# A change to a kernel

A Trainium2 kernel in Tile for eight cores. Each change is traced through the code before it is run; then its result is given, and at the end why.

## The inputs

From the reference program:

~~~python
kernel_name = 'mk_macaron_d1_jaxref_r2_a0cfcf'
_drawn_inputs = setup_float32
def setup_float32(seed: int=0):
    np.random.seed(seed)
    _w = jnp.asarray
    def _L0_attn_setup():
        import jax, jax.numpy as jnp
        import numpy as np
        import math
        B, T, E = (1, 1024, 512)
        H = 16
        D = E // H
        L = 64
        key = jax.random.key(0)
        ks = jax.random.split(key, 7)
        s = lambda fan: 1.0 / math.sqrt(fan)
        return {'hidden_states': jax.random.normal(ks[0], (B, T, E), dtype=jnp.float32), 'Wq': jax.random.normal(ks[1], (E, E), dtype=jnp.float32) * s(E), 'Wk_down': jax.random.normal(ks[2], (L, E), dtype=jnp.float32) * s(E), 'Wv_down': jax.random.normal(ks[3], (L, E), dtype=jnp.float32) * s(E), 'q_to_latent': jax.random.normal(ks[4], (H, D, L), dtype=jnp.float32) * s(D), 'v_up': jax.random.normal(ks[5], (H, L, D), dtype=jnp.float32) * s(L), 'Wout': jax.random.normal(ks[6], (E, E), dtype=jnp.float32) * s(E)}
    _L0_attn_in = _L0_attn_setup()
    def _L0_ffn_setup():
        import jax, jax.numpy as jnp
        import numpy as np
        CAPACITY_RATIO = 0.75
        key = jax.random.key(0)
        k1, k2, k3 = jax.random.split(key, 3)
        B, L, D = (4, 4096, 512)
        x = jax.random.normal(k1, (B, L, D), dtype=jnp.float32)
        w_router = jax.random.normal(k2, (D,), dtype=jnp.float32) * 0.02
        w_block = jax.random.normal(k3, (D, D), dtype=jnp.float32) * 0.02
        return {'x': x, 'w_router': w_router, 'w_block': w_block}
    _L0_ffn_in = _L0_ffn_setup()
    _d = {'L0_attn_hidden_states': _L0_attn_in['hidden_states'], 'L0_attn_Wq': _L0_attn_in['Wq'], 'L0_attn_Wk_down': _L0_attn_in['Wk_down'], 'L0_attn_Wv_down': _L0_attn_in['Wv_down'], 'L0_attn_q_to_latent': _L0_attn_in['q_to_latent'], 'L0_attn_v_up': _L0_attn_in['v_up'], 'L0_attn_Wout': _L0_attn_in['Wout'], 'L0_ffn_w_router': _L0_ffn_in['w_router'], 'L0_ffn_w_block': _L0_ffn_in['w_block']}
    _x0 = _d['L0_attn_hidden_states']
    _d['L0_attn_hidden_states'] = jax.random.normal(jax.random.fold_in(jax.random.key(0), 1), (8, 1024, 512), dtype=_x0.dtype)
    del _x0
    return _d
def setup_float32(seed=0):
    import zlib
    import numpy as np
    out = dict(_drawn_inputs(seed))
    spreads = {}
    factors = {}
    for name, (base, spread) in spreads.items():
        noise = np.random.default_rng([zlib.crc32(name.encode()), seed]).standard_normal(out[name].shape)
        drawn = base * np.exp(spread * noise) if base else spread * noise
        out[name] = jnp.asarray(drawn.astype(out[name].dtype))
    for name, factor in factors.items():
        out[name] = (out[name] * factor).astype(out[name].dtype)
    return out
def setup_inputs():
    return {k: jnp.asarray(v).astype(jnp.bfloat16) for k, v in setup_float32(0).items()}
~~~

## The kernel

This version passes the check below. Parts that the changes do not touch are left out, as marked.

~~~python
from concourse import bass, mybir
from concourse.libnrt import PhysicalAddress, get_dma_mask_from_physical, logical_to_physical_core_id
F = mybir.dt.float32
B = mybir.dt.bfloat16
AF = mybir.ActivationFunctionType
ALU = mybir.AluOpType
AX = mybir.AxisListType
PSUM = bass.MemoryType.PSUM
ET = mybir.EngineType
T, E, H, D, L = 1024, 512, 16, 32, 64
NT, KT_, NCH, CW = 8, 4, 4, 256
KSEL = 768
WARM0, WARM1 = 2.7, 4200
EPS = 1e-5
# ... lines 15 to 20 stand in the diff
POSTF = (642, 645, 646, 700)
class Sched:
    LAT = {"PE": 0.2, "ACT": 0.17, "DVE": 0.15, "POOL": 0.15, "SP": 2.2}
    SLOTS = {"ms": 2, "cx": 1, "lg3": 1, "lg2": 1, "s": 5}
    SWITCH = 0.108
    HOLD = {"PE": 0.25, "ACT": 0.6, "DVE": 0.8, "POOL": 0.6, "SP": 0.3}
    def __init__(self):
        self.ops, self.ready_keys, self.by_key = [], {}, {}
    def ext(self, key, t):
        self.ready_keys[key] = t
    phase = 0
    last = "lg_62"
    def op(self, eng, cost, fn, r=(), w=(), alloc=None, free=None, prio=0.0, mode=0, cols=0, ph=None):
        ph = self.phase if ph is None else ph
        r = list(r) + (["X"] if ph else []) + (["Y"] if ph == 2 else [])
        o = dict(eng=eng, ph=ph, cost=cost, fn=fn, r=list(r), w=list(w), alloc=alloc, free=list(free or ()), prio=prio, mode=mode, id=len(self.ops), cols=cols)
# ... lines 37 to 40 left out
    def run(self, dummy=None, warm=3900, between=None):
# ... lines 42 to 53 left out
        succ = [[] for _ in ops]
# ... lines 55 to 63 left out
        slots = {t: [0.0] * n for t, n in self.SLOTS.items()}
        pend_free = {f: len(v) for f, v in freers.items()}
        free_t = {}
        eng_t = {"PE": 0.0, "ACT": 0.0, "DVE": 0.0, "POOL": 0.0, "SP": 0.0}
        pe_mode = 0
        cand = {e: set() for e in eng_t}
        for o in ops:
            if nleft[o["id"]] == 0:
                cand[o["eng"]].add(o["id"])
# ... lines 73 to 76 left out
        while done < len(ops):
# ... lines 78 to 101 left out
            s, _, i = best
            o = ops[i]
            e = o["eng"]
# ... lines 105 to 141 left out
            for j in succ[i]:
                rt[j] = max(rt[j], end + (self.LAT[e] if ops[j]["eng"] != e else 0.13 if e == "DVE" else 0.0))
                nleft[j] -= 1
                if nleft[j] == 0:
                    cand[ops[j]["eng"]].add(j)
# ... lines 147 to 154 left out
class Now:
    def op(self, eng, cost, fn, **kw):
        fn()
def kernel(tc, ins, outs):
    nc = tc.nc
    V, S, G, PE, SP = nc.vector, nc.scalar, nc.gpsimd, nc.tensor, nc.sync
# ... lines 161 to 163 left out
    with tc.tile_pool(name="cst", bufs=1) as cst:
        wk_cm = tc.tile_pool(name="wk", bufs=2, reuse_waits="tile")
        wk = wk_cm.__enter__()
        psM_cm = tc.tile_pool(name="psM", bufs=1, space=PSUM, reuse_waits="tile")
        psM = psM_cm.__enter__()
        psS_cm = tc.tile_pool(name="psS", bufs=5, space=PSUM, reuse_waits="tile")
        ps = psS_cm.__enter__()
        su_cm = tc.tile_pool(name="su", bufs=1, reuse_waits="tile")
        su = su_cm.__enter__()
        x_sb = [su.tile([128, 2, E], B, name=f"x{i}") for i in range(4)]
        wcol = cst.tile([128, KT_, 2], B, name="wcol")
        S.dma_start(out=wcol[:, :, 0], in_=ins["L0_ffn_w_router"][:].rearrange("(k p) -> p k", p=128))
        for i in range(4):
            SP.dma_start(out=x_sb[i][:], in_=x_d[0, i * 256:(i + 1) * 256, :].rearrange("(a p) d -> p a d", p=128))
        wb = wk.tile([128, KT_, E], B, name="wb", tag="x2", bufs=2)
        SP.dma_start(out=wb[:], in_=ins["L0_ffn_w_block"][:, :].rearrange("(k p) e -> p k e", p=128))
        q2l = su.tile([128, 4, L], B, name="q2l")
        SP.dma_start(out=q2l[:], in_=ins["L0_attn_q_to_latent"][:, :, :].rearrange("h d l -> (h d) l").rearrange("(a p) l -> p a l", p=128))
        wo_n = su.tile([128, KT_, E], B, name="wo_n")
        wow = cst.tile([128, 4, 2], B, name="wow")
        xw = cst.tile([128, 2, 2], F, name="xw")
        nsw = cst.tile([128, 1], F, name="nsw")
        thr = [cst.tile([128, 2], F, name=f"thr{c}") for c in range(NCH - 1)]
        vup = cst.tile([128, H, D], B, name="vup")
        SP.dma_start(out=vup[64:128, :, :], in_=ins["L0_attn_v_up"][:, :, :].rearrange("h l d -> l h d"))
        wbc = cst.tile([128, E], B, name="wbc")
        SP.dma_start(out=wbc[:], in_=ins["L0_ffn_w_router"][:].unsqueeze(0).to_broadcast([128, E]))
        G.memset(wcol[:, :, 1], 1.0)
        mhalf = cst.tile([128, 8], F, name="mhalf")
        V.memset(mhalf[:], -0.5)
        ones = cst.tile([128, 128], B, name="ones")
        V.memset(ones[:], 1.0)
        ident = cst.tile([128, 128], B, name="ident")
        G.affine_select(out=ident[:], in_=ones[:], compare_op=ALU.is_equal, fill=0.0, base=0, pattern=[[-1, 128]], channel_multiplier=1)
        identf = cst.tile([128, 128], F, name="identf")
        G.tensor_copy(out=identf[:], in_=ident[:])
        tri = cst.tile([128, 128], B, name="tri")
        G.affine_select(out=tri[:], in_=ones[:], compare_op=ALU.is_gt, fill=0.0, base=0, pattern=[[1, 128]], channel_multiplier=-1)
# ... lines 202 to 204 left out
        V.memset(onem[:], 1.0 / E)
        dum = cst.tile([128, 1], F, name="dum")
        S.activation(out=dum[:], in_=mhalf[:, 0:1], func=AF.Gelu_apprx_tanh)
        wc = cst.tile([128, KT_, E], B, name="wc")
        wqT = cst.tile([128, KT_, E], B, name="wqT")
        wlT = cst.tile([128, KT_, 128], B, name="wlT")
        q2lT = cst.tile([64, 512], B, name="q2lT")
        woT = cst.tile([128, 4, E], B, name="woT")
        x1 = [cst.tile([128, E], F, name=f"x1_{i}") for i in range(NT)]
# ... lines 214 to 217 left out
        SP.dma_start(out=wo_n[:], in_=ins["L0_attn_Wout"][:, :].rearrange("(k p) d -> p k d", p=128))
        s1 = cst.tile([128, NT], F, name="s1")
        s2 = cst.tile([128, NT], F, name="s2")
        srow2 = cst.tile([128, T], F, name="srow2")
        Gb = [cst.tile([128, NT, CW], B, name=f"Gb{c}") for c in range(NCH)]
        Kc = [cst.tile([128, 4, CW], B, name=f"K{c}") for c in range(NCH)]
        Qc = [cst.tile([128, 4, CW], B, name=f"Q{c}") for c in range(NCH)]
        Vt = [cst.tile([128, H, 33], B, name=f"V{i}") for i in range(NT)]
        for i in range(NT):
            G.memset(Vt[i][:, :, 32:33], 1.0)
        yu = [cst.tile([128, 2, E], B, name=f"yu{c}") for c in range(NCH)]
        dl = [cst.tile([128, 2, E], B, name=f"dl{c}") for c in range(NCH)]
# ... lines 230 to 232 left out
        tiles = {}
        cxb = psM.tile([128, 512], F, name="cxb", tag="cx")
        cxv = cxb[:, 0:264].rearrange("p (a j d) -> p a j d", a=2, j=4)
        sc = Sched()
# ... lines 237 to 243 left out
        def evict(eng, out, in_):
            if eng == "ACT":
# ... lines 246 to 248 left out
        def ecost(eng, N):
            return aps(N) if eng == "ACT" else dps(N)
        def pt(pool, shape, dt, key, tag, bufs=None):
            kw = {} if bufs is None else {"bufs": bufs}
# ... lines 253 to 268 left out
        def wt(shape, dt, key, tag=None, bufs=None, pool=None):
            if key not in tiles:
                kw = {} if bufs is None else {"bufs": bufs}
                if tag is not None:
                    kw["tag"] = tag
                tiles[key] = (pool or wk).tile(shape, dt, name=key, **kw)
# ... lines 275 to 282 left out
        cms = su.tile([128, E], B, name="cms")
        xT = [wk.tile([128, 2, KT_, 128], B, name=f"xT{i}", tag="cn" if i < 3 else "gl", bufs=3 if i < 3 else 4) for i in range(4)]
        srow = su.tile([128, T], F, name="srow")
        for i in range(4):
            sc.ext(f"x{i}", 3.5 + 0.77 * i)
        for k, t in (("wb", 7.3), ("wlT", 9.6), ("wqT", 11.4), ("woT", 13.2), ("q2l", 8.0), ("vup", 9.0), ("wcol", 4.5), ("wo_n", 16.0)):
            sc.ext(k, t)
        def f():
            wu = pt(ps, [128, 512], F, "wu", "s")
            for r in range(27):
                PE.matmul(wu[:, 0:128], lhsT=ones[:], rhs=ones[:], start=True, stop=True)
            dm = cxb[:, 264:504]
            PE.matmul(dm, lhsT=zeros[:, 0:128], rhs=zeros[:], start=True, stop=True)
# ... lines 296 to 298 left out
        for i2 in range(4):
            def f(i2=i2):
                tp = pt(ps, [128, 2, KT_, 128], B, f"xtp{i2}", "s")
                for a in range(2):
                    for k in range(KT_):
                        PE.transpose(tp[:, a, k, :], x_sb[i2][:, a, k * 128:(k + 1) * 128], ident[:])
            sc.op("PE", 0.7, f, r=[f"x{i2}"], w=[f"xtp{i2}"], alloc=("s", f"xtp{i2}"), prio=-50 + i2)
            e = "ACT"
            def f(i2=i2, e=e):
                evict(e, xT[i2][:], tiles[f"xtp{i2}"][:])
            sc.op(e, ecost(e, 1024), f, r=[f"xtp{i2}"], w=[f"xT{i2}"], free=[f"xtp{i2}"], prio=-50 + i2)
            for a in range(2):
                i = i2 * 2 + a
                if i < NBN:
                    def f(i=i):
                        st = su.tile([128, 6], F, name=f"st1_{i}", tag="st", bufs=4)
                        V.bn_stats(out=st[:], in_=x_sb[i // 2][:, i % 2, :])
                        V.bn_aggr(out=mv[:, i, :], in_=st[:])
                    sc.op("DVE", 0.68, f, r=[f"x{i2}"], w=["mvA"], prio=-40 + i)
                else:
                    def f(i=i):
                        jk = su.tile([128, E], B, name=f"jk{i}", tag="jk", bufs=2)
                        S.activation(out=jk[:], in_=x_sb[i // 2][:, i % 2, :], func=AF.Square, accum_out=ssq[:, i:i + 1])
                    sc.op("ACT", 0.62, f, r=[f"x{i2}"], w=["ssq"], prio=-45 + i)
            def f(i2=i2):
                if i2 == 0:
                    scp_alloc()
                for a in range(2):
                    for k in range(KT_):
                        PE.matmul(tiles["scp"][:, i2 * 2 + a, :], lhsT=xT[i2][:, a, k, :], rhs=wcol[:, k, :], start=(k == 0), stop=(k == KT_ - 1))
            sc.op("PE", 0.3, f, r=[f"xT{i2}", "wcol"] + (["sc0"] if i2 else []), w=["scp"] + (["sc0"] if i2 == 0 else []), alloc=("cx", "scp") if i2 == 0 else None, prio=-60)
        def f():
            V.tensor_scalar(out=ve1[:, 0:NBN], in0=mv[:, 0:NBN, 1], scalar1=EPS, scalar2=None, op0=ALU.add)
        sc.op("DVE", 0.07, f, r=["mvA"], w=["ve1a"], prio=-30)
        def f():
            G.tensor_tensor(out=rstd1[:, 0:NBN], in0=ve1[:, 0:NBN], in1=mhalf[:, 0:NBN], op=ALU.pow)
        sc.op("POOL", 1.3, f, r=["ve1a"], w=["rstd1"], prio=-30)
        def f():
            swp = pt(psM, [128, 1], F, "swp", "ms", 2)
            for k in range(KT_):
                PE.matmul(swp[:], lhsT=wcol[:, k, 0:1].to_broadcast([128, 128]), rhs=ones[:, 0:1], start=(k == 0), stop=(k == KT_ - 1))
        sc.op("PE", 0.11, f, r=["wcol"], w=["swp"], alloc=("ms", "swp"), prio=-30)
        sc.op("DVE", 0.07, lambda: V.tensor_copy(out=sumw[:], in_=tiles["swp"][:]), r=["swp"], w=["sumw"], free=["swp"], prio=-30)
        def f():
            V.tensor_scalar(out=tmp1[:], in0=mv[:, :, 0], scalar1=sumw[:, 0:1], scalar2=None, op0=ALU.mult)
            V.tensor_tensor(out=tmp1[:], in0=tiles["scp"][:, :, 0], in1=tmp1[:], op=ALU.subtract)
        sc.op("DVE", 0.28, f, r=["mvA", "sumw", "scp"], w=["tmp1"], free=["scp"], prio=-30)
        sc.op("DVE", 0.1, lambda: V.tensor_tensor(out=s1[:], in0=tmp1[:], in1=rstd1[:], op=ALU.mult), r=["tmp1", "rstd1"], w=["s1"], prio=-30)
        for kk in range(4):
            def f(kk=kk):
                cm = pt(ps, [128, E], F, "cm", "s") if kk == 0 else tiles["cm"]
                PE.matmul(cm[:], lhsT=onem[:], rhs=wb[:, kk, :], start=(kk == 0), stop=(kk == KT_ - 1))
            sc.op("PE", 0.43, f, r=["wb"] + ([f"cm{kk - 1}"] if kk else []), w=[f"cm{kk}"], alloc=("s", "cm") if kk == 0 else None, prio=-25, cols=512)
        sc.op("ACT", 0.48, lambda: S.copy(out=cms[:], in_=tiles["cm"][:]), r=["cm3"], w=["cms"], free=["cm"], prio=-25)
        for k in range(KT_):
            e = "POOL" if k < 2 else "DVE"
            sc.op(e, 1.1 if k < 2 else 0.34, lambda k=k, e=e: (G if e == "POOL" else V).tensor_tensor(out=wc[:, k, :], in0=wb[:, k, :], in1=cms[:], op=ALU.subtract),
                  r=["cms"], w=["wc"], prio=-20)
        def wtrans(key, dst, srcs, dep, prio, parts=128):
            def f():
                tq = pt(ps, [parts, E], B, "tw" + key, "s")
                for a in range(4):
                    PE.transpose(tq[:, a * 128:(a + 1) * 128], srcs[a], ident[:])
# ... lines 362 to 366 left out
        for h in range(4):
            def f(h=h):
                rp = pt(ps, [128, CW], F, f"rpa{h}", "s")
                for i in range(2):
                    ii = h * 2 + i
                    PE.matmul(rp[:, i * 128:(i + 1) * 128], lhsT=s1[:, ii:ii + 1].to_broadcast([128, 128]), rhs=identf[:], start=True, stop=True)
            sc.op("PE", 0.53, f, r=["s1"], w=[f"rpa{h}"], alloc=("s", f"rpa{h}"), prio=(-30, -22, -12, -12)[h], cols=1024)
            e = "DVE" if h == 0 else "ACT"
            sc.op(e, 0.33, lambda h=h, e=e: evict(e, srow[:, h * CW:(h + 1) * CW], tiles[f"rpa{h}"][:]), r=[f"rpa{h}"], w=[f"srow{h}"], free=[f"rpa{h}"], prio=(-30, -22, -12, -12)[h])
        for i in range(NT):
            p = -15 if i < 2 else -8
            for kk in range(2):
                def f(i=i, kk=kk):
                    hp = pt(ps, [128, E], F, f"h1_{i}", "s") if kk == 0 else tiles[f"h1_{i}"]
                    for k in (2 * kk, 2 * kk + 1):
                        PE.matmul(hp[:], lhsT=xT[i // 2][:, i % 2, k, :], rhs=wc[:, k, :], start=(k == 0), stop=(k == KT_ - 1))
                sc.op("PE", 0.53, f, r=[f"xT{i // 2}", "wc"] + ([f"h1a{i}"] if kk else []), w=[f"h1{'ab'[kk]}{i}"], alloc=("s", f"h1_{i}") if kk == 0 else None, prio=p + 0.1 * i, cols=1024)
            def f(i=i):
                g = wt([128, E], B, f"g1_{i}", "g1", 8, su)
                S.activation(out=g[:], in_=tiles[f"h1_{i}"][:], func=AF.Gelu_apprx_tanh, scale=rstd1[:, i:i + 1])
            sc.op("ACT", 0.58, f, r=[f"h1b{i}", "rstd1"], w=[f"g1_{i}", "gelus"], free=[f"h1_{i}"], prio=p + 0.1 * i)
        def rank_ops(pref, s_col, srow_, c, pf, pool, prio, need, gcopies):
            o = c * CW
            g = lambda: wt([128, NT, CW], B, f"G{pref}{c}", "G", gcopies, pool)
            def fe():
                eq = wt([128, 2, 128], B, f"eq{pref}{c}", "eq", 4, pool)
                for a in range(2):
                    i = 2 * c + a
                    V.tensor_scalar(out=eq[:, a, :], in0=srow_[:, i * 128:(i + 1) * 128], scalar1=s_col[:, i:i + 1], scalar2=None, op0=ALU.is_equal)
            sc.op("DVE", 0.26, fe, r=need(c, [2 * c]), w=[f"eq0{pref}{c}"], prio=prio)
            def fm():
                eq = tiles[f"eq{pref}{c}"]
# ... lines 399 to 413 stand in the diff
                for a in range(2):
                    for J in range(NT):
                        PE.matmul(cnt[:, a:a + 1], lhsT=gg[:, J, a * 128:(a + 1) * 128], rhs=ones[:, 0:1], start=(J == 0), stop=False)
                    PE.matmul(cnt[:, a:a + 1], lhsT=eq[:, a, :], rhs=ones[:, 0:1], start=False, stop=True)
            sc.op("PE", 0.48, f, r=[f"eq{pref}{c}"] + [f"G{pref}{c}_{j}" for j in range(4)], w=[f"cnt{pref}{c}"], alloc=("ms", f"cnt{pref}{c}"), prio=prio)
        def ffn1_out(c, prio):
            sl = slice(2 * c, 2 * c + 2)
            rank_ops("a", s1, srow, c, None, su, prio, lambda c_, J: ["s1", f"srow{c_}"], 2)
            a1 = su.tile([128, 2], F, name=f"a1{c}")
            c1 = su.tile([128, 2], F, name=f"c1{c}")
            c0 = su.tile([128, 2], F, name=f"c0{c}")
            def f():
                V.tensor_scalar(out=a1[:], in0=tiles[f"cnta{c}"][:], scalar1=KSEL - 0.5, scalar2=0.5, op0=ALU.is_lt, op1=ALU.mult)
                V.scalar_tensor_tensor(out=c1[:], in0=a1[:], scalar=0.5, in1=rstd1[:, sl], op0=ALU.subtract, op1=ALU.mult)
                V.tensor_tensor(out=c0[:], in0=c1[:], in1=mv[:, sl, 0], op=ALU.mult)
                V.tensor_scalar(out=c1[:], in0=c1[:], scalar1=-1.0, scalar2=1.0, op0=ALU.mult, op1=ALU.add)
            sc.op("DVE", 0.72, f, r=[f"cnta{c}", "rstd1"], w=[f"a1{c}"], free=[f"cnta{c}"], prio=prio)
            for a in range(2):
                i = 2 * c + a
                e = "DVE" if c == 0 else "POOL"
                def f(a=a, i=i, e=e):
                    y = wt([128, E], F, f"y1_{i}", "y1", 2, su)
                    (V if e == "DVE" else G).tensor_scalar(out=y[:], in0=x_sb[c][:, a, :], scalar1=c1[:, a:a + 1], scalar2=c0[:, a:a + 1], op0=ALU.mult, op1=ALU.add)
                sc.op(e, 0.4 if e == "DVE" else 0.75, f, r=[f"a1{c}"], w=[f"y{i}"], prio=prio)
                def f(a=a, i=i):
                    V.scalar_tensor_tensor(out=x1[i][:], in0=tiles[f"g1_{i}"][:], scalar=a1[:, a:a + 1], in1=tiles[f"y1_{i}"][:], op0=ALU.mult, op1=ALU.add)
                sc.op("DVE", 0.66, f, r=[f"y{i}", f"g1_{i}"], w=[f"x1_{i}"], prio=prio)
        def stat_ops(key, c, ap, dep, prio):
            for j in range(2):
                def f(j=j):
                    st = wt([128, 2, 6], F, f"bs{key}{c}", "bs", 4)
                    V.bn_stats(out=st[:, j, :], in_=ap(j))
                sc.op("DVE", 0.61, f, r=dep(j), w=[f"bs{key}{c}{j}"], prio=prio)
            def f():
                mv_ = wt([128, 2, 2], F, f"mv{key}{c}", "mv", 4)
                st = tiles[f"bs{key}{c}"]
                for j in range(2):
                    V.bn_aggr(out=mv_[:, j, :], in_=st[:, j, :])
                ve = wt([128, 2], F, f"ve{key}{c}", "ve", 4)
                V.tensor_scalar(out=ve[:], in0=mv_[:, :, 1], scalar1=EPS, scalar2=None, op0=ALU.add)
            sc.op("DVE", 0.36, f, r=[f"bs{key}{c}0", f"bs{key}{c}1"], w=[f"st{key}{c}0", f"st{key}{c}1"], prio=prio)
            def f():
                rs = wt([128, 2], F, f"rs{key}{c}", "rs", 4)
                G.tensor_tensor(out=rs[:], in0=tiles[f"ve{key}{c}"][:], in1=mhalf[:, 0:2], op=ALU.pow)
            sc.op("POOL", 0.67, f, r=[f"st{key}{c}0", f"st{key}{c}1"], w=[f"rs{key}{c}"], prio=prio)
        def tr_ops(key, src, dep, prio, eng="DVE"):
            if eng == "SP":
                for a in range(2):
                    def f(a=a):
                        xt = wt([128, KT_, 2, 128], B, f"xt{key}", "xtb" if key[0] == "b" else "xt", 4 if key[0] == "b" else 3)
                        SP.dma_start_transpose(out=xt[:, :, a, :], in_=src()[:, a, :])
                    sc.op("SP", 1.17, f, r=dep(a), w=[f"xt{key}", f"xt{key}{a}"], prio=prio)
                return
            for a in range(2):
                def f(a=a):
                    tp = pt(psM, [128, KT_, 128], B, f"tp{key}{a}", "ms", 2)
                    for k in range(KT_):
                        PE.transpose(tp[:, k, :], src()[:, a, k * 128:(k + 1) * 128], ident[:])
                sc.op("PE", 0.27, f, r=dep(a), w=[f"tp{key}{a}"], alloc=("ms", f"tp{key}{a}"), prio=prio, cols=512)
                def f(a=a):
                    xt = wt([128, KT_, 2, 128], B, f"xt{key}", "xtb" if key[0] == "b" else "xt", 4 if key[0] == "b" else 3)
                    evict(eng, xt[:, :, a, :], tiles[f"tp{key}{a}"][:])
                sc.op(eng, ecost(eng, 512), f, r=[f"tp{key}{a}"], w=[f"xt{key}", f"xt{key}{a}"], free=[f"tp{key}{a}"], prio=prio)
        def qkv(c, prio, eng="DVE", teng="SP"):
            stat_ops("l", c, lambda j: x1[2 * c + j][:], lambda j: [f"x1_{2 * c + j}"], prio)
            for j in range(2):
                def f(j=j):
                    xa = wt([128, 2, E], B, f"xa{c}", "xa", 2)
                    V.tensor_scalar(out=xa[:, j, :], in0=x1[2 * c + j][:], scalar1=tiles[f"mvl{c}"][:, j, 0:1], scalar2=tiles[f"rsl{c}"][:, j:j + 1], op0=ALU.subtract, op1=ALU.mult)
# ... lines 483 to 485 left out
            def f():
                lp = pt(psM, [128, CW], F, f"lp{c}", "ms", 2)
                for k in range(KT_):
                    PE.matmul(lp[:], lhsT=wlT[:, k, :], rhs=xt(k), start=(k == 0), stop=(k == KT_ - 1))
            sc.op("PE", mm(4, 256), f, r=[f"xta{c}", "wlT"], w=[f"lp{c}"], alloc=("ms", f"lp{c}"), prio=prio, cols=1024)
            def f():
                lat = wt([128, CW], B, f"lat{c}", "lat", 2)
                evict("DVE", lat[:], tiles[f"lp{c}"][:])
            sc.op("DVE", dps(256), f, r=[f"lp{c}"], w=[f"lat{c}"], free=[f"lp{c}"], prio=prio)
            for hq in range(2):
                for a in range(2):
                    def f(hq=hq, a=a):
                        qp = pt(psM, [128, 2, CW], F, f"qp{c}{hq}", "ms", 2) if a == 0 else tiles[f"qp{c}{hq}"]
                        q = hq * 2 + a
                        for k in range(KT_):
                            PE.matmul(qp[:, a, :], lhsT=wqT[:, k, q * 128:(q + 1) * 128], rhs=xt(k), start=(k == 0), stop=(k == KT_ - 1))
                    sc.op("PE", mm(4, 256), f, r=[f"xta{c}"] + wqk + ([f"qp{c}{hq}0"] if a else []), w=[f"qp{c}{hq}{a}"], alloc=("ms", f"qp{c}{hq}") if a == 0 else None, prio=prio + hq, cols=1024)
                sc.op("DVE", dps(512), lambda hq=hq: evict("DVE", Qc[c][:, 2 * hq:2 * hq + 2, :], tiles[f"qp{c}{hq}"][:]), r=[f"qp{c}{hq}1"], w=[f"Q{c}_{hq}"], free=[f"qp{c}{hq}"], prio=prio + hq)
                def f(hq=hq):
                    kp = pt(psM, [128, 2, CW], F, f"kp{c}{hq}", "ms", 2)
                    for a in range(2):
                        q = hq * 2 + a
                        PE.matmul(kp[:, a, :], lhsT=q2lT[:, q * 128:(q + 1) * 128], rhs=tiles[f"lat{c}"][0:64, :], start=True, stop=True)
                sc.op("PE", mm(2, 256), f, r=[f"lat{c}", "q2lT"], w=[f"kp{c}{hq}"], alloc=("ms", f"kp{c}{hq}"), prio=prio + hq, cols=256)
                sc.op(eng, ecost(eng, 512), lambda hq=hq: evict(eng, Kc[c][:, 2 * hq:2 * hq + 2, :], tiles[f"kp{c}{hq}"][:]), r=[f"kp{c}{hq}"], w=[f"K{c}_{hq}"], free=[f"kp{c}{hq}"], prio=prio + hq)
            for j in range(2):
                def f(j=j):
                    vp = pt(psM, [128, E], F, f"vp{c}{j}", "ms", 2)
                    PE.matmul(vp[:], lhsT=tiles[f"lat{c}"][64:128, j * 128:(j + 1) * 128], rhs=vup[64:128, :, :].rearrange("p h d -> p (h d)"), start=True, stop=True)
                sc.op("PE", mm(1, 512), f, r=[f"lat{c}", "vup"], w=[f"vp{c}{j}"], alloc=("ms", f"vp{c}{j}"), prio=prio + 1, cols=256)
                sc.op(eng, ecost(eng, 512), lambda j=j: evict(eng, Vt[2 * c + j][:, :, 0:32], tiles[f"vp{c}{j}"][:].rearrange("p (h d) -> p h d", d=32)), r=[f"vp{c}{j}"], w=[f"V{2 * c + j}"], free=[f"vp{c}{j}"], prio=prio + 1)
        def ffn2(c, pf):
            sc.phase = (0, 1, 1, 2)[c]
            for j in range(2):
                for kk in range(2):
                    def f(j=j, kk=kk):
                        hp = pt(psM, [128, E], F, f"h2_{c}{j}", "ms", 2) if kk == 0 else tiles[f"h2_{c}{j}"]
                        for k in (2 * kk, 2 * kk + 1):
                            PE.matmul(hp[:], lhsT=tiles[f"xtb{c}"][:, k, j, :], rhs=wc[:, k, :], start=(k == 0), stop=(k == KT_ - 1))
                    sc.op("PE", mm(2, 512), f, r=[f"xtb{c}{j}"] + ([f"thr2", "ctp32"] if c == 0 else []) + ([f"h2_{c}{j}0"] if kk else []), w=[f"h2_{c}{j}{kk}"], alloc=("ms", f"h2_{c}{j}") if kk == 0 else None, prio=pf, cols=1024)
                def f(j=j):
                    g = wt([128, 2, E], B, f"gl{c}", "gl", 4)
                    S.activation(out=g[:, j, :], in_=tiles[f"h2_{c}{j}"][:], func=AF.Gelu_apprx_tanh, scale=2.0)
                sc.op("ACT", 0.58, f, r=[f"h2_{c}{j}1", "gelutab"], w=[f"gl{c}{j}"], free=[f"h2_{c}{j}"], prio=pf)
                sc.op("DVE", 0.66, lambda j=j: V.scalar_tensor_tensor(out=dl[c][:, j, :], in0=tiles[f"gl{c}"][:, j, :], scalar=0.5, in1=tiles[f"xn{c}"][:, j, :], op0=ALU.mult, op1=ALU.subtract), r=[f"gl{c}{j}"], w=[f"dl{c}"], prio=pf + 1 if c != 2 else 683, ph=2 if c == 2 else None)
            sc.phase = 0
        def score_cols():
            def f():
                wp = pt(psM, [128, 4, 2], F, "wowp", "ms", 2)
                for q in range(4):
                    for k in range(KT_):
                        PE.matmul(wp[:, q, :], lhsT=wo_n[:, k, q * 128:(q + 1) * 128], rhs=wcol[:, k, :], start=(k == 0), stop=(k == KT_ - 1))
            sc.op("PE", 0.45, f, r=["wo_n", "wcol"], w=["wowp"], alloc=("ms", "wowp"), prio=300)
            def f():
                V.tensor_copy(out=wow[:], in_=tiles["wowp"][:])
                V.tensor_scalar(out=nsw[:], in0=sumw[:], scalar1=-1.0 / E, scalar2=None, op0=ALU.mult)
            sc.op("DVE", 0.14, f, r=["wowp", "sumw"], w=["wow", "wo_done"], free=["wowp"], prio=300)
            for j in range(2):
                sc.op("DVE", 0.72, lambda j=j: V.scalar_tensor_tensor(out=dl[3][:, j, :], in0=x1[6 + j][:], scalar=1.0, in1=wbc[:], op0=ALU.mult, op1=ALU.mult, accum_out=xw[:, j, 0:1]), r=[f"x1_{6 + j}"], w=["xw"], prio=560)
            sc.op("DVE", 0.07, lambda: V.tensor_scalar(out=xw[:, :, 1], in0=tiles["mvl3"][:, :, 0], scalar1=float(E), scalar2=None, op0=ALU.mult), r=["stl30", "stl31"], w=["xw"], prio=400)
# ... lines 546 to 549 left out
        def post(c, prio, st, pf):
            x2 = lambda: wt([128, 2, E], F, f"x2_{c}", "x2", 2)
            if c < NCH - 1:
                tr_ops(f"c{c}", lambda: tiles[f"cn{c}"], lambda a: [f"cn{c}_{q}" for q in range(4)], prio, "SP")
                cT = lambda: tiles[f"xtc{c}"]
                ck = f"xtc{c}"
            else:
                cT = lambda: wt([128, 4, 2, 128], B, f"cT{c}", "cT", 1)
                ck = f"cT{c}"
                for q in range(4):
                    def f(q=q):
                        tp = ptt([128, 2, 128], B, f"ctp{c}{q}", "ms" if q < 3 else "lg2")
                        for a in range(2):
                            PE.transpose(tp[:, a, :], tiles[f"cn{c}"][:, a, q * 128:(q + 1) * 128], ident[:])
                    sc.op("PE", mm(2, 128), f, r=[f"cn{c}_{q}"], w=[f"ctp{c}{q}"], alloc=("ms" if q < 3 else "lg2", f"ctp{c}{q}"), prio=prio, cols=256)
                    sc.op("DVE", dps(256), lambda q=q: evict("DVE", cT()[:, q, :, :], tiles[f"ctp{c}{q}"][:]), r=[f"ctp{c}{q}"], w=[f"cT{c}"], free=[f"ctp{c}{q}"], prio=prio)
# ... lines 566 to 569 left out
            for j in range(2):
                for qq in range(2):
                    def f(j=j, qq=qq):
                        if c < NCH - 1:
                            if qq == 0:
                                pt(psM, [128, E], F, f"op{c}{j}", "ms", 2)
# ... lines 576 to 581 left out
                sc.op("DVE", dps(512), lambda j=j: V.tensor_tensor(out=x2()[:, j, :], in0=opw(j), in1=x1[2 * c + j][:], op=ALU.add), r=[f"op{c}{j}1", f"x1_{2 * c + j}"] + ([f"yu{c - 2}0", f"yu{c - 2}1"] if c >= 2 else []), w=[f"x2_{c}{j}"], free=[f"op{c}{j}" if c < 3 else "op3"], prio=prio + 1 * st)
# ... lines 583 to 586 left out
            if c < NCH - 1:
                stat_ops("f", c, lambda j: x2()[:, j, :], lambda j: [f"x2_{c}{j}"], prio + 1 * st)
            else:
# ... lines 590 to 592 left out
                for j in range(2):
                    sc.op("ACT", 0.52, lambda j=j: S.activation(out=dl[3][:, j, :], in_=x2()[:, j, :], func=AF.Square, accum_out=ssq3[:, j:j + 1]), r=[f"x2_{c}{j}", "xw", "gelutab"], w=["ssq3"], prio=prio + st)
                def f():
                    V.tensor_tensor(out=A[:], in0=tiles["op3"][:, 2, 0:4].rearrange("p (j k) -> p j k", j=2), in1=xw[:], op=ALU.add)
                    V.tensor_scalar(out=mvf[:, :, 0], in0=A[:, :, 1], scalar1=1.0 / E, scalar2=None, op0=ALU.mult)
                    V.tensor_tensor(out=mu2[:], in0=mvf[:, :, 0], in1=mvf[:, :, 0], op=ALU.mult)
                sc.op("DVE", 0.4, f, r=["sw", "xw"], w=["mu2"], free=["op3"], prio=prio + st)
                sc.op("DVE", 0.13, lambda: V.scalar_tensor_tensor(out=rawc[:], in0=A[:, :, 1], scalar=nsw[:, 0:1], in1=A[:, :, 0], op0=ALU.mult, op1=ALU.add), r=["mu2", "wow"], w=["rawc"], prio=prio + st)
                def f():
                    V.scalar_tensor_tensor(out=vef[:], in0=ssq3[:], scalar=1.0 / E, in1=mu2[:], op0=ALU.mult, op1=ALU.subtract)
                    V.tensor_scalar(out=vef[:], in0=vef[:], scalar1=0.0, scalar2=EPS, op0=ALU.max, op1=ALU.add)
                sc.op("DVE", 0.25, f, r=["ssq3", "mu2"], w=["vef3"], prio=prio + st)
                sc.op("POOL", 0.67, lambda: G.tensor_tensor(out=rsf[:], in0=vef[:], in1=mhalf[:, 0:2], op=ALU.pow), r=["vef3"], w=["rsf3"], prio=prio + st)
                sc.op("DVE", 0.13, lambda: V.scalar_tensor_tensor(out=s2[:, 6:8], in0=rawc[:], scalar=0.5, in1=rsf[:], op0=ALU.mult, op1=ALU.mult), r=["rawc", "rsf3"], w=["s2_3"], prio=prio + st)
                sc.phase = 2
            def f():
                rh = wt([128, 2], F, f"rh{c}", "rh", 2)
                V.tensor_scalar(out=rh[:], in0=tiles[f"rsf{c}"][:], scalar1=0.5, scalar2=None, op0=ALU.mult)
            sc.op("DVE", 0.07, f, r=[f"rsf{c}"], w=[f"rh{c}"], prio=prio + 1.5 * st)
            for j in range(2):
                def f(j=j):
                    xn = wt([128, 2, E], B, f"xn{c}", "xn", 4)
                    V.tensor_scalar(out=xn[:, j, :], in0=x2()[:, j, :], scalar1=tiles[f"mvf{c}"][:, j, 0:1], scalar2=tiles[f"rh{c}"][:, j:j + 1], op0=ALU.subtract, op1=ALU.mult)
                sc.op("DVE", 0.5, f, r=[f"rh{c}"] + ([f"xn{c}0"] if j else []), w=[f"xn{c}{j}"], prio=prio + 2 * st if c < 3 else 695)
            tr_ops(f"b{c}", lambda: tiles[f"xn{c}"], lambda a: [f"xn{c}{a}"], prio + 2 * st if c < 3 else 695, "SP" if c < NCH - 1 else "ACT")
            if c < NCH - 1:
                def f():
                    sp_ = pt(psM, [128, 2, 2], F, f"sp{c}", "ms", 2)
                    for j in range(2):
                        for k in range(KT_):
                            PE.matmul(sp_[:, j, :], lhsT=tiles[f"xtb{c}"][:, k, j, :], rhs=wcol[:, k, :], start=(k == 0), stop=(k == KT_ - 1))
                sc.op("PE", 0.22, f, r=[f"xtb{c}"], w=[f"sp{c}"], alloc=("ms", f"sp{c}"), prio=prio + 2 * st)
                sc.op("DVE", 0.07, lambda: V.tensor_copy(out=s2[:, 2 * c:2 * c + 2], in_=tiles[f"sp{c}"][:, :, 0]), r=[f"sp{c}"], w=[f"s2_{c}"], free=[f"sp{c}"], prio=prio + 2 * st)
            for j in range(2):
                sc.op("POOL" if c < 3 else "DVE", 1.11 if c < 3 else 0.66, lambda j=j: (G if c < 3 else V).tensor_tensor(out=yu[c][:, j, :], in0=x2()[:, j, :], in1=tiles[f"xn{c}"][:, j, :], op=ALU.add), r=[f"xn{c}{j}"], w=[f"yu{c}{j}"], prio=prio + 2 * st if c < 3 else pf + 2)
# ... lines 628 to 630 left out
        def psL():
            if not psL_box:
                psS_cm.__exit__(None, None, None)
                psL_cm = tc.tile_pool(name="psL", bufs=1, space=PSUM, reuse_waits="tile")
                psL_box.append((psL_cm, psL_cm.__enter__()))
            return psL_box[0][1]
        slot = 0
# ... lines 638 to 659 left out
        def group(c, g, cap, k):
# ... lines 661 to 668 left out
            def f():
                lg = pt(psL(), [128, cap, 512], F, f"lg_{k}", f"lg{cap}")
                for b in range(2):
                    for u, (q, sp, j) in enumerate(g):
                        N = 128 if (dg[u] and b) else CW
                        PE.matmul(lg[:, u, b * CW:b * CW + N], lhsT=Kc[sp][32 * j:32 * j + 32, q, b * 128:(b + 1) * 128],
                                  rhs=Qc[c][32 * j:32 * j + 32, q, CW - N:CW], start=True, stop=True)
            need = set()
            for (q, sp, j) in g:
                need |= {f"Q{c}_{q // 2}", f"K{sp}_{q // 2}"}
            sc.op("PE", 0.27, f, r=sorted(need) + ["exptab"], w=[f"lg_{k}"], alloc=(f"lg{cap}", f"lg_{k}"), prio=k * 10 - (60 if k < 4 else 0), mode=1, cols=n * 128)
            pks = [None] * n
            for ri, (u0, u1, d) in enumerate(runs):
                w = 384 if d else 512
                def f(u0=u0, u1=u1, w=w):
                    p = wt([128, cap, 512], B, f"p_{k}", f"p{cap}", 3)
                    S.activation(out=p[:, u0:u1, :w], in_=tiles[f"lg_{k}"][:, u0:u1, :w], func=AF.Exp, scale=0.125)
                back = [f"av_{k - 6}"] if k >= 6 else []
                sc.op("ACT", 0.051 + 0.833e-3 * (u1 - u0) * w, f, r=[f"lg_{k}"] + back, w=[f"p0_{k}_{ri}"], free=[f"lg_{k}"], prio=k * 10 + ri * 0.1)
                pk = f"p0_{k}_{ri}"
                if d:
                    def f(u0=u0, u1=u1):
                        v = tiles[f"p_{k}"][:, u0:u1, :].rearrange("p n (b w) -> p n b w", w=256)[:, :, :, 0:128]
                        G.affine_select(out=v, in_=v, pattern=[[0, u1 - u0], [0, 2], [1, 128]], compare_op=ALU.is_ge, fill=0.0, base=0, channel_multiplier=-1)
                    sc.op("POOL", 0.13 + 0.228 * (u1 - u0), f, r=[pk], w=[f"pm_{k}_{ri}"], prio=k * 10)
                    pk = f"pm_{k}_{ri}"
# ... lines 695 to 697 left out
            for qi, q in enumerate(qs):
# ... lines 699 to 704 left out
                def f(q=q, us=us, first=first):
                    cx = cxv
                    p = tiles[f"p_{k}"]
                    for b in range(2):
                        for u, sp, j in us:
                            for tt in range(2):
                                if dg[u] and b and not tt:
                                    continue
                                o = b * CW + (0 if (dg[u] and b) else tt * 128)
# ... lines 714 to 716 left out
                nb = sum(3 if dg[u] else 4 for u, _, _ in us)
                vs = sorted({f"V{2 * sp + b}" for u, sp, j in us for b in range(2)})
                sc.op("PE", 0.027 * nb, f, r=sorted({pks[u] for u, _, _ in us}) + vs + ([f"cxs{c}{q}"] if not first else []), w=([f"av_{k}"] if qi == len(qs) - 1 else []) + [f"cxd{c}{q}"] + ([f"cxs{c}{q}"] if first else []),
                      alloc=("cx", f"cx{c}_{q}") if first else None, prio=k * 10 + 21, cols=33 * nb)
                if last:
                    def f(q=q):
                        cn = wt([128, 2, E], B, f"cn{c}", "cn", 3)
                        cx = cxv
                        V.reciprocal(out=recs[:, c, q, :, :], in_=cx[:, :, :, 32])
                        V.tensor_tensor(out=cn[:, :, q * 128:(q + 1) * 128].rearrange("p a (j d) -> p a j d", d=32), in0=cx[:, :, :, 0:32],
                                        in1=recs[:, c, q, :, :].unsqueeze(3).to_broadcast([128, 2, 4, 32]), op=ALU.mult)
                    sc.op("DVE", 0.5, f, r=[f"cxd{c}{q}"], w=[f"cn{c}_{q}"], free=[f"cx{c}_{q}"], prio=k * 10 + 20)
        eqb = {}
        def topk2(m, prio):
            def f():
                rp = ptt([128, CW], F, f"rpb{m}", "ms" if m < 3 else "lg3")
                for a in range(2):
                    i = 2 * m + a
                    PE.matmul(rp[:, a * 128:(a + 1) * 128], lhsT=s2[:, i:i + 1].to_broadcast([128, 128]), rhs=identf[:], start=True, stop=True)
            sc.op("PE", 0.53, f, r=[f"s2_{m}"], w=[f"rpb{m}"], alloc=("ms" if m < 3 else "lg3", f"rpb{m}"), prio=prio)
            sc.op("DVE", dps(256), lambda: evict("DVE", srow2[:, m * CW:(m + 1) * CW], tiles[f"rpb{m}"][:]), r=[f"rpb{m}"], w=[f"srow2_{m}"], free=[f"rpb{m}"], prio=prio)
            def cmp(c, J):
                o = c * CW
                w = min(max((J + 1) * 128 - o, 0), CW)
                if w > 0:
                    V.tensor_scalar(out=Gb[c][:, J, :w], in0=srow2[:, o:o + w], scalar1=s2[:, J:J + 1], scalar2=None, op0=ALU.is_lt)
                if w < CW:
                    V.tensor_scalar(out=Gb[c][:, J, w:], in0=srow2[:, o + w:o + CW], scalar1=s2[:, J:J + 1], scalar2=None, op0=ALU.is_le)
            def f():
                eq = wt([128, 2, 128], B, f"eqb{m}", f"eqb{m}", 1, cst)
                for a in range(2):
                    i = 2 * m + a
                    V.scalar_tensor_tensor(out=eq[:, a, :], in0=srow2[:, i * 128:(i + 1) * 128], scalar=s2[:, i:i + 1], in1=tri[:], op0=ALU.is_equal, op1=ALU.mult)
            sc.op("DVE", 0.5, f, r=[f"srow2_{m}"], w=[f"eqb{m}"], prio=prio + 0.1)
            for c in range(m):
                sc.op("DVE", 0.42, lambda c=c: [cmp(c, J) for J in (2 * m, 2 * m + 1)], r=[f"s2_{m}", f"srow2_{c}"], w=[f"Gb{c}" if m < 3 else f"Gx{c}"], prio=prio + 0.2 + ((-80, -75, -28)[c] if m == 3 else 0), ph=(1, 1, 2)[c] if m == 3 else 0)
            for Jp in range(m + 1):
                sc.op("DVE", 0.42 if Jp < m else 0.53, lambda Jp=Jp: [cmp(m, J) for J in (2 * Jp, 2 * Jp + 1)], r=[f"srow2_{m}"], w=[f"Gb{m}"], prio=prio + 0.3 + (30 if m == 3 else 0))
        def part(c, prio):
            def f():
                cnt = pt(psM, [128, 2], F, f"cntp{c}", "ms", 2)
                eq = tiles[f"eqb{c}"]
                for a in range(2):
                    for J in range(6):
                        PE.matmul(cnt[:, a:a + 1], lhsT=Gb[c][:, J, a * 128:(a + 1) * 128], rhs=ones[:, 0:1], start=(J == 0), stop=False)
                    PE.matmul(cnt[:, a:a + 1], lhsT=eq[:, a, :], rhs=ones[:, 0:1], start=False, stop=True)
            sc.op("PE", 0.38, f, r=[f"Gb{c}", f"eqb{c}"], w=[f"cntp{c}"], alloc=("ms", f"cntp{c}"), prio=prio)
            sc.op("DVE", 0.1, lambda: V.tensor_scalar(out=thr[c][:], in0=tiles[f"cntp{c}"][:], scalar1=-1.0, scalar2=KSEL - 0.5, op0=ALU.mult, op1=ALU.add), r=[f"cntp{c}"], w=[f"thr{c}"], free=[f"cntp{c}"], prio=prio)
        def mix(c, prio):
            sc.phase = 1 if c < 2 else 2
            def f():
                cnt = ptt([128, 2], F, f"cntb{c}", "lg2")
                for a in range(2):
                    if c < 3:
                        for J in (6, 7):
                            PE.matmul(cnt[:, a:a + 1], lhsT=Gb[c][:, J, a * 128:(a + 1) * 128], rhs=ones[:, 0:1], start=(J == 6), stop=(J == 7))
                        continue
                    for J in range(NT):
                        PE.matmul(cnt[:, a:a + 1], lhsT=Gb[c][:, J, a * 128:(a + 1) * 128], rhs=ones[:, 0:1], start=(J == 0), stop=False)
# ... lines 776 to 779 left out
            def f():
                if c < 3:
                    V.tensor_tensor(out=sel[:], in0=tiles[f"cntb{c}"][:], in1=thr[c][:], op=ALU.is_lt)
                else:
                    V.tensor_scalar(out=sel[:], in0=tiles[f"cntb{c}"][:], scalar1=KSEL - 0.5, scalar2=None, op0=ALU.is_lt)
            sc.op("DVE", 0.1, f, r=[f"cntb{c}"], w=[f"sel{c}"], free=[f"cntb{c}"], prio=prio)
            sc.phase = 1 if c == 0 else 2
            def f():
                for a in range(2):
                    V.tensor_scalar(out=mine[c][:, a, :], in0=dl[c][:, a, :], scalar1=tiles[f"sel{c}"][:, a:a + 1], scalar2=None, op0=ALU.mult)
                V.tensor_tensor(out=mine[c][:], in0=mine[c][:], in1=yu[c][:], op=ALU.add)
# ... lines 791 to 793 left out
        def close_su():
            su_cm.__exit__(None, None, None)
            tl_cm = tc.tile_pool(name="tl", bufs=1, reuse_waits="tile")
            tl_ = tl_cm.__enter__()
            box["tl"] = tl_cm
            box["every"] = [tl_.tile([128, 7, 2, E], B, name=f"ev{c}") for c in range(3)]
# ... lines 800 to 810 left out
        sc.phase = 0
# ... lines 812 to 815 left out
        sc.phase = 0
# ... lines 817 to 820 left out
        sc.phase = 0
        def enter_cc():
            box["ev3"] = nc.dram_tensor("ev3", [7, 128, 2, E], B)
# ... lines 824 to 828 left out
        sc.op("POOL", 1.2, enter_cc, r=["xtb20", "xtb21", "su_closed", f"av_{npl}"], w=["cc"], prio=641)
# ... lines 830 to 838 left out
        cns = [f"cn{c}_{q}" for c in range(NCH) for q in range(4)]
        sc.op("DVE", 0.4, lambda: reduce_recs(0, 0, 120), r=cns[:-1], w=["fl0"], prio=645)
        def f():
            reduce_recs(1, 120, 128)
            V.tensor_scalar(out=fl[:, 0:2], in0=fl[:, 0:2], scalar1=1e-20, scalar2=None, op0=ALU.is_ge)
            V.scalar_tensor_tensor(out=fl[:, 0:2], in0=fl[:, 2:4], scalar=1e20, in1=fl[:, 0:2], op0=ALU.is_le, op1=ALU.mult)
            V.tensor_tensor(out=okb[:], in0=fl[:, 0:1], in1=fl[:, 1:2], op=ALU.mult)
        sc.op("DVE", 0.4, f, r=cns + ["fl0", "cT3"], w=["okb"], prio=635)
        def f():
            tiles["okp"] = cxb[0:1, 504:505]
            PE.matmul(cxb[0:1, 504:505], lhsT=okb[:], rhs=ones[:, 0:1], start=True, stop=True, skip_group_check=True)
# ... lines 850 to 863 left out
        def slow():
            e0 = wk.tile([128, 3, 512], B, name="se0", tag="p3", bufs=3)[:].rearrange("p a b -> p (a b)")
# ... lines 866 to 869 left out
            cnS = wk.tile([128, 2, 512], B, name="se1", tag="p2", bufs=3)
            cTS = wk.tile([128, 2, 512], B, name="se2", tag="p2", bufs=3)[:].rearrange("p a b -> p (a b)").rearrange("p (q a d) -> p q a d", q=4, a=2)
# ... lines 872 to 874 left out
            for c in range(NCH):
# ... lines 876 to 917 left out
                x2 = [tiles["x2_3"][:, j, :] for j in range(2)] if c == NCH - 1 else x2S
# ... lines 919 to 961 left out
        sc.run(dummy=(0.124, 240, WARM0, keep_warm), warm=WARM1, between=between)
# ... lines 963 to 993 left out
~~~

## The check

Each version is built for the chip and then run in the instruction-level simulator with its race detector on. The run must end, and the outputs must be finite and agree with the reference within bounds. A version can fail by a data race, a semaphore race, a deadlock, NaN or inf, wrong values, a read of memory that it has not written, or a refusal by the build. The simulator fills memory that was never written with NaN and refuses most reads of bytes that still belong to an earlier tile. Tile gives a tile its slot at its first write; tiles of one tag take their slots in the order in which the code first writes them, while other ready work may be reordered; a deadlock over slots is found when the kernel is built.

## Change 1, to the kernel above

~~~diff
--- before.py
+++ after.py
@@ -15,6 +15,7 @@
 def input_shard_spec():
     return {"L0_attn_hidden_states": (("core_a", "core_b", "hbm"), None, None)}
 QD = 5
+GPOOL = {(1, 3), (2, 2), (2, 3), (3, 2), (3, 3)}
 GAP = 0.3
 POSTP = (100, 102, 104, 64)
 POSTS = 5
@@ -399,15 +400,16 @@
                 G.affine_select(out=eq[:], in_=eq[:], compare_op=ALU.is_gt, fill=0.0, base=0, pattern=[[0, 2], [1, 128]], channel_multiplier=-1)
             sc.op("POOL", 0.36, fm, r=[f"eq0{pref}{c}"], w=[f"eq{pref}{c}"], prio=prio)
             for Jp in range(4):
-                def f(Jp=Jp):
+                def f(Jp=Jp, eng=None):
                     gg = g()
                     for J in (2 * Jp, 2 * Jp + 1):
                         w = min(max((J + 1) * 128 - o, 0), CW)
                         if w > 0:
-                            V.tensor_scalar(out=gg[:, J, :w], in0=srow_[:, o:o + w], scalar1=s_col[:, J:J + 1], scalar2=None, op0=ALU.is_lt)
+                            eng.tensor_scalar(out=gg[:, J, :w], in0=srow_[:, o:o + w], scalar1=s_col[:, J:J + 1], scalar2=None, op0=ALU.is_lt)
                         if w < CW:
-                            V.tensor_scalar(out=gg[:, J, w:], in0=srow_[:, o + w:o + CW], scalar1=s_col[:, J:J + 1], scalar2=None, op0=ALU.is_le)
-                sc.op("DVE", 0.42 if Jp != c else 0.5, f, r=need(c, [2 * Jp]), w=[f"G{pref}{c}_{Jp}"], prio=prio)
+                            eng.tensor_scalar(out=gg[:, J, w:], in0=srow_[:, o + w:o + CW], scalar1=s_col[:, J:J + 1], scalar2=None, op0=ALU.is_le)
+                e = "POOL" if (c, Jp) in GPOOL else "DVE"
+                sc.op(e, (0.42 if Jp != c else 0.5) if e == "DVE" else 0.9, lambda f=f, e=e: f(eng=V if e == "DVE" else G), r=need(c, [2 * Jp]), w=[f"G{pref}{c}_{Jp}"], prio=prio)
             def f():
                 cnt = pt(psM, [128, 2], F, f"cnt{pref}{c}", "ms", 2)
                 gg, eq = tiles[f"G{pref}{c}"], tiles[f"eq{pref}{c}"]
~~~

### Trace

1. Hunk one adds the constant `GPOOL`, five (c, Jp) pairs. Hunk two changes the comparison closure `f` in `rank_ops`: it gains `eng=None`, `V.tensor_scalar` becomes `eng.tensor_scalar`, and the `sc.op` picks "POOL" with cost 0.9 for pairs in `GPOOL`, otherwise "DVE" with the old cost. Touched buffers: tile `G{pref}{c}` (tag "G", `gcopies` slots, [128, 8, 256] bf16), read operands `srow_` and `s_col`. No PSUM, no shape change.

2. Closure binding. Does `f` reach the scheduler with the right function? `lambda f=f, e=e: f(eng=V if e == "DVE" else G)` freezes both at definition, and `Jp=Jp` is frozen in `f`. The later `def f():` for the count rebinds the name only. `o`, `c`, `g`, `srow_`, `s_col` are per-call locals of `rank_ops`. `e` is a new local of `rank_ops`; `ffn1_out` has its own `e`, bound again with a default. `eng` is never None when called, since the only caller shown is this lambda.

3. Indices by hand, c=1, o=256. Jp=0: J=0 gives w=max(128-256,0)=0, so one `is_le` over 256 columns; J=1 likewise 0. Jp=1: J=2 gives w=128, both halves; J=3 gives w=256, only `is_lt`. Jp=3: J=6 gives min(640,256)=256, one `is_lt`. So (1,3) is two full-width instructions on POOL. For c=2, o=512: Jp=2, J=4 gives w=128, J=5 gives 256; three instructions on POOL. (3,2): o=768, J=4 gives w=0, J=5 gives w=0; two. (3,3): J=6 gives 128, J=7 gives 256; three. Widths are nonzero wherever issued.

4. Operand legality on GpSimd. The skill forbids GpSimd any PSUM operand. The only caller shown is `rank_ops("a", s1, srow, c, None, su, ...)`; `srow` is an `su` tile, `s1` a `cst` tile, `gg` an `su` tile: all SBUF. `tensor_scalar` with a [128,1] fp32 pointer scalar on G already occurs for `y1` (`(V if e == "DVE" else G).tensor_scalar(... scalar1=c1[:, a:a + 1] ...)`), bf16 output included. Compare ops `is_lt`/`is_le` on G: the printed code has G comparing only in `affine_select`; the ALU set is one enumeration, and no printed rule refuses a compare in a GpSimd `tensor_scalar`. `scalar2=None` is carried as before. This stays a small residue, as the Trainium skill does not say.

5. Values. A comparison of fp32 values gives 1.0 or 0.0 on either engine; bf16 holds these exactly. Inputs are the same fp32 words, so `is_lt` and `is_le` give equal bits. Counts are unchanged.

6. Readers and ordering. The count op has `r=[f"eq{pref}{c}"] + [f"G{pref}{c}_{j}" for j in range(4)]`, and the key `w=[f"G{pref}{c}_{Jp}"]` is kept, so it is emitted after all four writers. Tile tracks true dependencies per tile and creates semaphores between POOL and PE. Two engines now write one tile in disjoint columns J; even if Tile were to order them by tile, that adds a wait only.

7. Slots and deadlock. Tag "G" has two slots, four tiles Ga0..Ga3. `wt` creates the tile on the first emitted op of each c, whichever engine. Could POOL's Ga2 write come before DVE's Ga1 write, in Tile order? First-write order follows emission, a single linear order from `sc.run`. Ga2's slot waits for cnt of Ga0. Could emission put Ga2's and Ga3's first writes ahead of Ga0's count, whose missing DVE writes sit behind on a queue? Priorities of the c values are in unseen lines. Emission already permitted this on DVE: `alloc` covers only PSUM tags, so the G slots never were in `Sched`'s slot count.

8. A POOL variant of that: POOL reaches (2,2) while the eq of an earlier c, `fm` on POOL at the same prio, is queued after. Then Ga2 waits for cnt a0, which needs `eqa0` from POOL behind it: a cycle. Chunk 0's pairs are all on DVE, and its `eq0` and `fm` need only `srow0`. (2,*) needs `srow2`, whose row transpose has prio -12 against -30 for chunk 0. For Ga3 the release is Ga1's count, needing (1,3) and `eqa1` on POOL. `srow1` at -22 precedes `srow3` at -12, and if chunk prios rise with c, POOL takes chunk 1's ops first. `POOL` ops of y1 (tag "y1", two slots) wait on DVE results at chunk order too.

9. y1 neighbours: y for c≥1 needs `a1{c}`, hence cnt c, so it cannot be emitted before its G ops. The order of emission respects data keys; its release, `x1` on DVE, depends only on g1 and y.

10. Shared port and quadrants: DVE and GpSimd lock costs time only; all operands start at partition 0. GpSimd cores each own 16 partitions, and reads are same-partition.

11. Weighing: riskiest is the new POOL write into a two-slot "G" tile; the kept key `w=[f"G{pref}{c}_{Jp}"]` and chunk order close it, save the unseen priorities. Compare legality on GpSimd is the other residue. A pass is forecast.

Verdict before the run: it passes the check (chance of passing: 80 in 100).

### Result

The version deadlocked.

~~~text
concourse.bass_interp.DeadlockException: Deadlock detected!
Tile Ga3_506 (needed by I-507, InstTensorScalarPtr from kernel.py::410) is waiting for a slot of tag 'G' of pool 'su' (bufs=2); all of that tag's slots are held by Ga1_446, Ga2_477.
If the tiles on a line above must be live at the same time, raise bufs= for their tag or give some of them another tag.
Core 0, ins I-508, InstTensorScalarPtr from kernel.py::410 deadlocked waiting for instruction I-507, InstTensorScalarPtr from kernel.py::410 to start in instruction I-508
Core 0, ins I-515, InstTensorScalarPtr from kernel.py::408 deadlocked waiting for instruction I-508, InstTensorScalarPtr from kernel.py::410 to start in instruction I-515
Core 0, ins I-516, InstTensorScalarPtr from kernel.py::410 deadlocked waiting for instruction I-515, InstTensorScalarPtr from kernel.py::408 to start in instruction I-516
Core 0, ins I-517, InstTensorScalarPtr from kernel.py::408 deadlocked waiting for instruction I-516, InstTensorScalarPtr from kernel.py::410 to start in instruction I-517
Core 0, ins I-545, InstTensorTensor from kernel.py::459 deadlocked waiting for instruction I-517, InstTensorScalarPtr from kernel.py::408 to start in instruction I-545
Core 0, ins I-555, InstTensorScalarPtr from kernel.py::484 deadlocked waiting for instruction I-545, InstTensorTensor from kernel.py::459 to complete in instruction I-555
Core 0, ins I-558, InstTensorScalarPtr from kernel.py::484 deadlocked waiting for instruction I-545, InstTensorTensor from kernel.py::459 to complete in instruction I-558
Core 0, ins I-558, InstTensorScalarPtr from kernel.py::484 deadlocked waiting for instruction I-555, InstTensorScalarPtr from kernel.py::484 to start in instruction I-558
Core 0, ins I-560, InstMatmult from kernel.py::473 deadlocked waiting for instruction I-555, InstTensorScalarPtr from kernel.py::484 to complete in instruction I-560
Core 0, ins I-561, InstMatmult from concourse/kernel
~~~

## Trying a fix

The message says Ga3 lacks a slot of tag 'G', whose two are held by Ga1 and Ga2. Line 410 twice, then 408, 410, 408 is exactly (3,2) then (3,3): I-507, I-508, I-515 to I-517, now on POOL through `GPOOL`. Behind them stands I-545, the `pow` of `stat_ops`; the `xa` writes I-555 and I-558 need it, and transpose I-560 needs I-555. The list is cut there; likely chunk 1's count, which frees Ga1, stands behind that work, closing the cycle. `Sched` counts PSUM slots only, so nothing orders Ga3's writes after that count. A repair has to supply that edge: a read key on the count `gcopies` chunks back. It costs no space, unlike a third slot, keeps all five pairs on POOL and covers Ga2 after Ga0.

~~~diff
--- before.py
+++ after.py
@@ -410,5 +410,5 @@
                             eng.tensor_scalar(out=gg[:, J, w:], in0=srow_[:, o + w:o + CW], scalar1=s_col[:, J:J + 1], scalar2=None, op0=ALU.is_le)
                 e = "POOL" if (c, Jp) in GPOOL else "DVE"
-                sc.op(e, (0.42 if Jp != c else 0.5) if e == "DVE" else 0.9, lambda f=f, e=e: f(eng=V if e == "DVE" else G), r=need(c, [2 * Jp]), w=[f"G{pref}{c}_{Jp}"], prio=prio)
+                sc.op(e, (0.42 if Jp != c else 0.5) if e == "DVE" else 0.9, lambda f=f, e=e: f(eng=V if e == "DVE" else G), r=need(c, [2 * Jp]) + ([f"cnt{pref}{c - gcopies}"] if c >= gcopies else []), w=[f"G{pref}{c}_{Jp}"], prio=prio)
             def f():
                 cnt = pt(psM, [128, 2], F, f"cnt{pref}{c}", "ms", 2)
~~~

The count reads all four parts of its G tile, so once it is emitted every access of that tile precedes the new first write; each wait for a G slot then points backwards in the emitted order. No tile grows and no value changes. The new edges run from lower chunks to higher ones, so they form no cycle. The risk is that the changed order of emission exposes another tag that `Sched` does not count, such as "y1" with two slots, or an unseen constraint in the left-out lines. Chance of passing: 82 in 100.

The patched version passed the check.

The run confirms that the added key ends the reported slot wait without another hidden fault showing; the patched version was not run on a chip. By the printed code, chunk 1's count is the last reader of `Ga1`. The message is cut before it names that count, so the link that closes the cycle is inferred. The patch cures the fault for the check and keeps all five pairs on Pool. It gives up emitting a chunk's G writes before the count two chunks back. Tag "y1", with two slots, also has no such key.

## Why change 1 failed

A tile's first write waits until a slot of its tag is free, and, where the order of its engine is fixed, as here by `tc.manual_schedule`, later work of its engine waits behind it; the message bears this out. `SLOTS` has no "G", so the order in which `Sched` emits operations must itself keep work that the release needs from standing behind that write. Before the change every G write ran on DVE, so none stood before the `pow` of `stat_ops` in Pool's queue.

On a chip. The build stops while the instructions are being ordered, so no program exists and nothing reaches a chip.

On a chip. The build stops while the instructions are being ordered, so no program exists and nothing reaches a chip.

The trace in hindsight. Step 8 asked the right question and closed it wrongly. "POOL takes chunk 1's ops first" may have held, but `Ga1` is freed by its count on PE, fed by DVE writes too, not by Pool's share alone. `prio` only ranks operations that are ready, and chunk 3's G writes are ready once `s1` and `srow3` exist. The Pool neighbours listed were `eq`, G and `y1`; the `pow` of `stat_ops`, which the `xa` writes in the message need, was not listed.

Step 7 saw that `alloc` does not cover tag "G", then dismissed it with "Emission already permitted this on DVE". On DVE no Pool `pow` stood behind those writes. `SLOTS`, `need` and the last argument 2 of `rank_ops` printed this hazard; the exact emission order rests on left-out lines of `run` and on chunk priorities that are not printed.

Step 3 skipped (2,3), harmlessly: two `is_lt`. Step 4 gives `y1` a bf16 output, but the code makes that tile `F`; this did no harm, since the patched version passes with the bf16 G writes and their compares on Pool. Step 11 repeats the conclusion of step 8: neither the kept key nor chunk order holds back `Ga3`'s first write until a slot is free. The patched version's key on the count two chunks back does.

To carry over. When writes to a rotating tag move to another engine, check whether the scheduler models that tag's slots, and list everything behind the first write on the new engine that the release of the held slots may need.
